# A change to a kernel

A Trainium2 kernel in raw Bass. Each change is traced through the code before it is run; then its result is given, and at the end why.

## The inputs

From the reference program:

~~~python
kernel_name = 'mk_adj_ffn_d1_adj_r2_a80c9a'
~~~

The reference program's inputs, by name, type and shape:

~~~text
x: float32 [128, 128, 128]
adj: int32 [128, 128, 128]
L0_gnn_a0: float32 [128, 1]
L0_gnn_a1: float32 [128, 1]
L0_gnn_a2: float32 [128, 1]
L0_gnn_a3: float32 [128, 1]
L0_gnn_bias: float32 [128]
L0_ffn_gate_w: float32 [128, 16]
L0_ffn_gate_b: float32 [16]
L0_ffn_w1: float32 [16, 128, 256]
L0_ffn_w2: float32 [16, 128, 256]
L0_ffn_w3: float32 [16, 256, 128]
~~~

## The kernel

This version passes the check below. Parts that the changes do not touch are left out, as marked.

~~~python
from contextlib import ExitStack
import concourse.bass as bass
from concourse import mybir
G, P, D = 128, 128, 128
E, HID = 16, 256
KINDS = 4
GB = 4
GROUPS = G // GB
EPS = 1e-5
NEG = -1.0e30
TOKENS = G * P
CAP = TOKENS + P
FULL_TILES = 2 * TOKENS // P
TILES = FULL_TILES + E - 1
DUMMY = E * CAP
XS_ROWS = DUMMY + E * P
# ... lines 17 to 23 stand in the diff
LAST = TILES - (TPG * (GROUPS - 1) - (E - 1))
LIST = TILES + LAST
DEPTH = 4
ALU = mybir.AluOpType
# ... lines 28 to 31 left out
U32 = mybir.dt.uint32
I32 = mybir.dt.int32
X = mybir.AxisListType.X
def build(nc, x, adj, a0, a1, a2, a3, bias, gate_w, gate_b, w1, w2, w3, out):
    xs = nc.dram_tensor("dispatched", [XS_ROWS, ROW], F32, kind="Internal").ap()
    y = nc.dram_tensor("expert_rows", [Y_ROWS, D], F32, kind="Internal").ap()
    with ExitStack() as ctx:
        def sb(name, shape, dt=F32):
            return ctx.enter_context(nc.sbuf_tensor(name, shape, dt))
        def ps(name):
            return ctx.enter_context(nc.psum_tensor(name, [P, 512], F32))
        def sem(name):
            return ctx.enter_context(nc.semaphore(name))
        xall = sb("xall", [P, G * D])
        w12 = sb("w12", [P, E * 2 * HID])
        w3s = sb("w3s", [P, E * 2 * D])
        adji = [sb(f"adji{b}", [P, GB * P], I32) for b in range(2)]
        adjb = sb("adjb", [P, GB * P], BF16)
        st = sb("st", [P, 2 * GB, 6])
        mv = sb("mv", [P, 2 * GB, 2])
# ... lines 52 to 58 stand in the diff
        mask = sb("mask", [P, KINDS, GB * P], U16)
        sel = sb("sel", [P, GB * P])
        lk = sb("lk", [P, GB * P])
        al = sb("al", [P, GB * P])
        hx = [sb(f"hx{b}", [P, 2 * GB * ROW]) for b in range(2)]
        h2T = sb("h2T", [P, GB * P])
        lg = sb("lg", [P, GB, E])
        lg2 = sb("lg2", [P, GB, E])
        eq = sb("eq", [P, GB, E])
        wq = sb("wq", [P, GB, E])
        oh1 = sb("oh1", [P, GB, E])
        oh2 = sb("oh2", [P, GB, E])
        m1 = sb("m1", [P, GB])
        m2 = sb("m2", [P, GB])
        mx = sb("mx", [P, GB])
        dlt = sb("dlt", [P, GB])
        th = sb("th", [P, GB])
        dsp = sb("dsp", [P, GB * E], BF16)
        pos = sb("pos", [P, GB, E])
        pm = sb("pm", [P, 2, GB, E])
        slotf = sb("slotf", [P, 2, GB])
        slot = [sb(f"slot{b}", [P, 2 * GB], U32) for b in range(2)]
        run = sb("run", [P, E])
# ... lines 82 to 87 left out
        padx = sb("padx", [P, E, ROW])
        padi = sb("padi", [P, E], I32)
        padi2 = sb("padi2", [P, E], I32)
        pslot = sb("pslot", [P, E], U32)
        basef = sb("basef", [1, E])
        cnti = sb("cnti", [1, E], I32)
        cnth = sb("cnth", [1, E], I32)
        full = sb("full", [1, E])
        done = sb("done", [1, E])
        new = sb("new", [1, E])
        pre = [sb(f"pre{i}", [1, 2 * E]) for i in range(2)]
        sx = sb("sx", [1, E])
        reg = sb("reg", [1, E + 1])
        dreg = sb("dreg", [1, E])
        cmp = sb("cmp", [1, LAST, E])
        pr = sb("pr", [1, LAST, E])
        ek = sb("ek", [1, LAST])
        rr = sb("rr", [1, LAST])
        cidx = sb("cidx", [1, LAST])
        cidx128 = sb("cidx128", [1, LAST])
        listE = sb("listE", [1, LIST], I32)
        listR = sb("listR", [1, LIST], I32)
        tailf = sb("tailf", [1, 1])
        taili = sb("taili", [1, 1], I32)
        ident = sb("ident", [P, P])
        identb = sb("identb", [P, P], BF16)
        tri = sb("tri", [P, P], BF16)
# ... lines 115 to 120 stand in the diff
        iop = sb("iop", [P, 1])
        bE = ctx.enter_context(nc.psum_tensor("bE", [P, 2, 512], F32))
        bT, bR, bH0, bH1, bXH, bO = [ps(n) for n in ("bT", "bR", "bH0", "bH1", "bXH", "bO")]
        bH = [bH0, bH1]
        adjTp = bR[:, 0:GB * P // 2].bitcast(BF16)
        s_x = [sem(f"x_landed{b}") for b in range(2)]
        s_adj = [sem(f"adj_landed{b}") for b in range(2)]
        s_w = sem("weights_landed")
        s_small = sem("small_landed")
        s_c = sem("pool_constants")
        s_cv = sem("dve_constants")
        s_pad0 = sem("pads_built")
        s_dummy = sem("dummy_tiles_stored")
        s_ln = sem("norm_steps")
        s_h = sem("h_written")
        s_adjb = sem("adj_cast")
        s_th = sem("h_transposed")
        s_sc = sem("h_scaled")
        s_adjT = sem("adjT_copied")
        s_mask = sem("masks")
        s_clr = sem("sel_cleared")
        s_e = sem("e_ready")
        s_sel = sem("e_selected")
        s_lk = sem("leaky")
# ... lines 145 to 151 stand in the diff
        s_h2T = sem("h2T_copied")
        s_lg = sem("logits")
        s_rt = sem("route_steps")
        s_gt = sem("gate_tanh")
        s_gate = sem("gates_written")
        s_pf = sem("prefix")
        s_so = sem("slot_steps")
        s_li = sem("list_steps")
        s_list = sem("list_appended")
        s_disp = [sem(f"dispatched{b}") for b in range(2)]
        s_padi = sem("pad_slots")
# ... lines 163 to 178 left out
        def wait(eng, s, count):
            if not isinstance(count, int) or count > 0:
                eng.wait_ge(s, count)
        def apart(eng):
# ... lines 183 to 207 stand in the diff
            with eng.Fori(LOOP[0], LOOP[1]) as s:
                walk(fn, s, LOOP[0], LOOP[1] - 1)
            for s in range(LOOP[1], LAST_S + 1):
                walk(fn, s, s, s)
        def has(s, c):
            return not isinstance(s, int) or 0 <= 2 * TPG * s + c < TILES
        def tile(s, c):
            return s * (2 * TPG) + c
# ... lines 216 to 221 stand in the diff
            x_g = x.rearrange("g p d -> p g d")
            adj_g = adj.rearrange("g i j -> i g j")
            def load_group(u, s, b):
                if isinstance(u, int) and u >= GROUPS:
                    return
                sp.dma_start(xall[:, bass.ds(u * (GB * D), GB * D)].rearrange("p (g d) -> p g d", g=GB),
                             x_g[:, bass.ds(u * GB, GB), :]).then_inc(s_x[b], 16)
# ... lines 229 to 245 left out
            sp.dma_start(xs[DUMMY:DUMMY + E * P, :].rearrange("(e p) r -> p e r", p=P), padx[:, :, :]).then_inc(s_dummy, 16)
            sp.wait_ge(s_dummy, 16)
            def body(step, s, b, c):
                u = s * 2 + b
                if step == "T1" and not (isinstance(s, int) and u + 2 >= GROUPS):
                    wait(sp, s_adjb, u + 1)
                    apart(sp)
# ... lines 253 to 263 stand in the diff
                    sp.dma_start(xg[c % RING][:, :], xs[bass.ds(row, P), :]).then_inc(s_xg[c % RING], 16)
            program(sp, body)
            yin = [w12[:, r * 1024:(r + 1) * 1024] for r in range(4)]
            y_g = y[0:2 * TOKENS, :].rearrange("(g p c) d -> p g (c d)", p=P, c=2)
            for r in range(YRING):
                last = max(t for t in range(TILES) if t % YRING == r)
                sp.wait_ge(s_y[r], 16 * (last // YRING + 1))
# ... lines 271 to 273 left out
            with sp.Fori(1, GROUPS // 4) as t:
                for r in range(4):
                    sp.wait_ge(s_a2, t * 4 + (r - 3))
                    sp.dma_start(yin[r].rearrange("p (g d) -> p g d", g=GB),
                                 y_g[:, bass.ds(t * (4 * GB) + r * GB, GB), :]).then_inc(s_yin[r], 16)
        @block.gpsimd
        def _(pool):
            nc.gpsimd.memset(ident[:, :], 0.0).then_inc(s_c, 1)
            nc.gpsimd.memset(identb[:, :], 0.0).then_inc(s_c, 1)
# ... lines 283 to 288 stand in the diff
                           allow_small_or_imprecise_dtypes=True).then_inc(s_c, 1)
            nc.gpsimd.iota(run[:, :], pattern=[[CAP, E]], base=0, channel_multiplier=0,
                           allow_small_or_imprecise_dtypes=True).then_inc(s_c, 1)
            nc.gpsimd.iota(basef[:, :], pattern=[[CAP, E]], base=0, channel_multiplier=0,
                           allow_small_or_imprecise_dtypes=True).then_inc(s_c, 1)
            nc.gpsimd.iota(cidx[:, :], pattern=[[1, LAST]], base=0, channel_multiplier=0,
                           allow_small_or_imprecise_dtypes=True).then_inc(s_c, 1)
            nc.gpsimd.iota(cidx128[:, :], pattern=[[P, LAST]], base=0, channel_multiplier=0,
                           allow_small_or_imprecise_dtypes=True).then_inc(s_c, 1)
            nc.gpsimd.iota(tok[:, :].rearrange("p (u c g) -> p u c g", c=2, g=GB),
# ... lines 299 to 332 stand in the diff
                            out=xs[:, :], out_offset=bass.IndirectOffsetOnAxis(ap=pslot[:, e:e + 1], axis=0),
                            in_=padx[:, e, :], in_offset=None).then_inc(s_pads, 16)
                if step == "F" and has(s, c - DEPTH):
                    o = c - DEPTH
                    wait(pool, s_yo, tile(s, o) + 1)
                    apart(pool)
                    nc.gpsimd.indirect_dma_start(
                        out=y[:, :],
                        out_offset=bass.IndirectOffsetOnAxis(ap=xg[o % RING][:, D:D + 1].bitcast(U32), axis=0),
                        in_=yo[o % YRING][:, :], in_offset=None).then_inc(s_y[o % YRING], 16)
# ... lines 343 to 357 stand in the diff
                    for g in range(GB):
                        last = nc.tensor.transpose(adjTp[:, g * P:(g + 1) * P], adjb[:, g * P:(g + 1) * P], identb[:, :])
                    last.then_inc(s_th, 1)
                if step in ("E01", "E23"):
                    wait(pe, s_sc, u + 1)
                    pair = 0 if step == "E01" else 1
                    wait(pe, s_sel, (u * 2 + pair) * KINDS)
                    for g in (2 * pair, 2 * pair + 1):
# ... lines 366 to 378 stand in the diff
                if step == "LOG":
                    wait(pe, s_h2T, u + 1)
                    wait(pe, s_adjT, (u + 2) if not (isinstance(s, int) and u + 1 >= GROUPS) else GROUPS)
                    for g in range(GB):
                        last = nc.tensor.matmul(bR[:, g * E:(g + 1) * E], h2T[:, g * P:(g + 1) * P], gw[:, :], start=True, stop=True)
                    last.then_inc(s_lg, 1)
                if step == "PREF":
# ... lines 386 to 391 left out
                    for g in range(GB):
                        last = nc.tensor.matmul(bR[:, 2 * n:2 * n + E], ones[:, :], dsp[:, g * E:(g + 1) * E],
                                                start=False, stop=(g == GB - 1), skip_group_check=True)
                    last.then_inc(s_pf, 1)
                if step == "F":
                    slot_f(s, b, c)
            def slot_f(s, b, c):
                u = s * 2 + b
                x_, h_, t_, o_ = c, c - 1, c - 3, c - DEPTH
# ... lines 401 to 408 stand in the diff
                        wait(pe, s_xg[x_ % RING], 16 * lap(s, x_, RING))
                        last = nc.tensor.transpose(bXH[:, 0:P], xg[x_ % RING][:, 0:D], ident[:, :])
                    if has(s, t_):
                        wait(pe, s_hid, tile(s, t_) + 1)
                        for h in range(2):
                            last = nc.tensor.transpose(bXH[:, (1 + h) * P:(2 + h) * P], hid[t_ % 2][:, h * P:(h + 1) * P], ident[:, :])
                    last.then_inc(s_tp, 1)
# ... lines 416 to 421 left out
                if has(s, o_):
# ... lines 423 to 425 left out
                    for h in range(2):
                        last = nc.tensor.matmul(bO[:, 0:D], xh[(c - 1) % 2][:, (1 + h) * P:(2 + h) * P],
                                                w3s[:, bass.ds(e * (2 * D) + h * D, D)], start=(h == 0), stop=(h == 1))
                    last.then_inc(s_o, 1)
            program(pe, body)
# ... lines 431 to 449 stand in the diff
                if step == "TANH":
# ... lines 451 to 457 stand in the diff
                if step == "F":
                    x_, h_, t_, o_ = c, c - 1, c - 3, c - DEPTH
                    if has(s, x_) or has(s, t_):
                        lo = 0 if has(s, x_) else P
                        hi = 3 * P if has(s, t_) else P
                        wait(act, s_tp, tile(s, c) + 1)
                        wait(act, s_hp, tile(s, c) - 1 if has(s, c - 2) else 0)
                        wait(act, s_o, tile(s, c) - 4)
                        nc.scalar.activation(xh[c % 2][:, lo:hi], bXH[:, lo:hi], ACT.Copy).then_inc(s_xh, 1)
                    if has(s, h_):
                        wait(act, s_hp, tile(s, h_) + 1)
                        wait(act, s_hid, tile(s, h_) - 1)
                        nc.scalar.activation(sl[h_ % 2][:, :], bH[h_ % 2][:, 0:HID], ACT.Silu).then_inc(s_sl, 1)
                    if has(s, o_):
                        wait(act, s_o, tile(s, o_) + 1)
# ... lines 473 to 478 stand in the diff
            with act.Fori(0, GROUPS // 4) as t:
                for r in range(4):
                    act.wait_ge(s_a2, t * 4 + (r + 1))
                    act.dma_start(out_g[:, bass.ds(t * (4 * GB) + r * GB, GB), :],
                                  yout[r].rearrange("p (g d) -> p g d", g=GB)).then_inc(s_out[r], 16)
            for r in range(4):
                act.wait_ge(s_out[r], 16 * (GROUPS // 4))
# ... lines 486 to 493 stand in the diff
            v.memset(pre[1][:, :], 0.0)
            v.memset(tailf[:, :], 0.0)
# ... lines 496 to 660 stand in the diff
                    dve.wait_ge(s_so, at + 1)
                    v.tensor_tensor(pm[:, 0, :, :], pos[:, :, :], oh1[:, :, :], ALU.mult).then_inc(s_so, 1)
                    v.tensor_tensor(pm[:, 1, :, :], pos[:, :, :], oh2[:, :, :], ALU.mult).then_inc(s_so, 1)
# ... lines 664 to 683 stand in the diff
                        wait(dve, s_sl, tile(s, h_) + 1)
# ... lines 685 to 692 stand in the diff
            def combine(t, r):
                dve.wait_ge(s_yin[r], t * 16 + 16)
                wait(dve, s_out[r], t * 16)
                xv = xall[:, bass.ds(t * (4 * GB * D) + r * GB * D, GB * D)].rearrange("p (g d) -> p g d", g=GB)
                v.tensor_tensor(yout[r], yin[r][:, :, 0, :], yin[r][:, :, 1, :], ALU.add).then_inc(s_a1, 1)
                dve.wait_ge(s_a1, t * 4 + (r + 1))
                v.tensor_tensor(yout[r], yout[r], xv, ALU.add).then_inc(s_a2, 1)
# ... lines 700 to 707 left out
def kernel(**inputs):
# ... lines 709 to 714 left out
    for name in _INS:
        a = _np.ascontiguousarray(inputs[name])
        arrays[f"in_{name}"] = a
        args.append(nc.dram_tensor(f"in_{name}", a.shape, _mybir.dt.from_np(a.dtype), kind="ExternalInput").ap())
# ... lines 719 to 722 left out
~~~

## The check

Each version is built for the chip and then run in the instruction-level simulator with its race detector on. The run must end, and the outputs must be finite and agree with the reference within bounds. A version can fail by a data race, a semaphore race, a deadlock, NaN or inf, wrong values, a read of memory that it has not written, or a refusal by the build. The simulator fills memory that was never written with NaN and refuses most reads of bytes that still belong to an earlier tile.

## Change 1, to the kernel above

~~~diff
--- before.py
+++ after.py
@@ -17,7 +17,7 @@
 Y_ROWS = 2 * TOKENS + 2 * E * P
 ROW = D + 2
 TPG = FULL_TILES // GROUPS
-LAG = 4
+LAG = 5
 RING = 16
 YRING = 8
 NEW = TPG + E - 1
@@ -52,7 +52,8 @@
         ve = sb("ve", [P, 2 * GB])
         rs = sb("rs", [P, 2 * GB])
         nt = sb("nt", [P, 2 * GB])
-        hN = sb("hN", [P, GB * D])
+        nmr = sb("nmr", [P, 2 * GB])
+        hN = [sb(f"hN{b}", [P, GB * D]) for b in range(2)]
         hT = sb("hT", [P, GB * P])
         sc = sb("sc", [P, GB, KINDS, P])
         adjT = sb("adjT", [P, GB * P], BF16)
@@ -115,6 +116,9 @@
         ones = sb("ones", [P, P], BF16)
         acol = sb("acol", [P, KINDS])
         biasr = sb("biasr", [P, D])
+        bres = sb("bres", [P, D])
+        bpart = sb("bpart", [P, D], BF16)
+        bias3 = sb("bias3", [P, GB * D], BF16)
         gw = sb("gw", [P, E])
         gbr = sb("gbr", [P, E])
         wt = sb("wt", [P, E])
@@ -145,7 +149,8 @@
         s_tanh = sem("tanh")
         s_al = sem("alpha")
         s_go = sem("gnn_out")
-        s_xb = sem("x_plus_bias")
+        s_bias = sem("bias_split_steps")
+        s_hx = sem("second_rows_copied")
         s_x1 = sem("x1_written")
         s_h2 = sem("h2_written")
         s_t2 = sem("h2_transposed")
@@ -183,25 +188,25 @@
             eng.sem_inc(s_apart, 1)
         def bc(ap, shape):
             return ap.to_broadcast(shape)
-        ORDER = ["ADJ", "F0", "T1", "LOG", "F1", "ROUTE", "MASK", "F2", "E01", "PREF", "F3", "SLOT", "E23",
-                 "F4", "D0", "TANH", "F5", "D1", "LIST", "OUT", "F6", "LN2", "F7", "T2"]
-        BEHIND = {"LOG", "ROUTE", "PREF", "SLOT", "LIST", "D0", "D1"}
+        ORDER = [("OUT", 1), ("F", 0), ("X1", 0), ("T1", 0), ("EVA", 0), ("F", 1), ("D0", 2), ("NA", 0), ("EVB", 0), ("F", 2),
+                 ("D1", 2), ("NB", 0), ("EVC", 0), ("F", 3), ("D2", 2), ("MASK", 0), ("E01", 0), ("H2", 1), ("T2", 1), ("F", 4),
+                 ("D3", 2), ("CP01", 0), ("H2T", 1), ("LOG", 1), ("HX", 1), ("H1", -1), ("E23", 0), ("F", 5), ("RA", 1),
+                 ("F", 6), ("RB", 1), ("TANH", 0), ("PREF", 1), ("F", 7), ("ADJ", -1), ("SLOT", 1)]
+        NORMS = ("X1", "NA", "NB")
         LAST_S = (TILES - 1 + DEPTH + TPG * LAG) // (2 * TPG)
         def walk(fn, s, first, last):
             for b in range(2):
-                for step in ORDER:
-                    if step[0] == "F":
-                        c = TPG * (b - LAG) + int(step[1:])
+                for step, back in ORDER:
+                    if step == "F":
+                        c = TPG * (b - LAG) + back
                         if 2 * TPG * last + c >= 0 and 2 * TPG * first + c < TILES + DEPTH:
                             fn("F", s, b, c)
                         continue
-                    lo, hi = 2 * first + b, 2 * last + b
-                    if step in BEHIND:
-                        if hi >= 1 and lo <= GROUPS:
-                            fn(step, s if b else s - 1, 1 - b, None)
-                    elif lo < GROUPS:
-                        fn(step, s, b, None)
-        LOOP = (3, GROUPS // 2 - 1)
+                    at = b - back
+                    lo, hi = 2 * first + at, 2 * last + at
+                    if hi >= 0 and lo < (GROUPS + 2 if step in NORMS else GROUPS):
+                        fn(step, s + at // 2 if at // 2 else s, at % 2, None)
+        LOOP = (4, GROUPS // 2 - 1)
         def program(eng, fn):
             for s in range(LOOP[0]):
                 walk(fn, s, s, s)
@@ -216,6 +221,8 @@
         def lap(s, c, ring):
             per = 2 * TPG // ring
             return s * per + (c // ring) + 1
+        NORM = 14
+        LI = 17
         hxv = [h[:, :].rearrange("p (c g r) -> p c g r", c=2, r=ROW) for h in hx]
         @block.sync
         def _(sp):
@@ -253,11 +260,11 @@
                     load_group(u + 2, s + 1, b)
                 if step == "F" and has(s, c):
                     if (c + TPG * LAG) % TPG == 0:
-                        if not (isinstance(s, int) and u - 1 > GROUPS):
-                            wait(sp, s_list, u - 1)
+                        if not (isinstance(s, int) and u - 2 > GROUPS):
+                            wait(sp, s_list, u - 2)
                             apart(sp)
-                            wait(sp, s_disp[b], s * (2 * GB * 16))
-                        if isinstance(s, int) and u == GROUPS + 1:
+                            wait(sp, s_disp[1 - b], (s - 1 + b) * (2 * GB * 16))
+                        if isinstance(s, int) and u == GROUPS + 2:
                             sp.wait_ge(s_pads, 16 * E)
                     row = sp.value_load(listR[0:1, bass.ds(tile(s, c), 1)], min_val=0, max_val=XS_ROWS - P)
                     wait(sp, s_y[c % YRING], 16 * lap(s, c - RING, YRING))
@@ -283,6 +290,7 @@
             nc.gpsimd.memset(tri[:, :], 1.0).then_inc(s_c, 1)
             nc.gpsimd.memset(ones[:, :], 1.0).then_inc(s_c, 1)
             nc.gpsimd.memset(padx[:, :, :], 0.0).then_inc(s_c, 1)
+            nc.gpsimd.memset(bias3[:, :], 0.0).then_inc(s_c, 1)
             nc.gpsimd.iota(wt[:, :], pattern=[[-1, E]], base=E, channel_multiplier=0,
                            allow_small_or_imprecise_dtypes=True).then_inc(s_c, 1)
             nc.gpsimd.iota(iop[:, :], pattern=[[0, 1]], base=0, channel_multiplier=1,
@@ -299,34 +307,29 @@
                            pattern=[[2 * P * GB, GROUPS], [1, 2], [2 * P, GB]], base=0, channel_multiplier=2).then_inc(s_c, 1)
             nc.gpsimd.iota(padi[:, :], pattern=[[P, E]], base=2 * TOKENS, channel_multiplier=1).then_inc(s_c, 1)
             nc.gpsimd.iota(padi2[:, :], pattern=[[P, E]], base=2 * TOKENS + E * P, channel_multiplier=1).then_inc(s_c, 1)
-            pool.wait_ge(s_c, 14)
+            pool.wait_ge(s_c, 15)
             nc.gpsimd.affine_select(out=ident[:, :], in_=ident[:, :], compare_op=ALU.not_equal, fill=1.0,
                                     base=0, pattern=[[-1, P]], channel_multiplier=1).then_inc(s_c, 1)
             nc.gpsimd.affine_select(out=identb[:, :], in_=identb[:, :], compare_op=ALU.not_equal, fill=1.0,
                                     base=0, pattern=[[-1, P]], channel_multiplier=1).then_inc(s_c, 1)
             nc.gpsimd.affine_select(out=tri[:, :], in_=tri[:, :], compare_op=ALU.is_gt, fill=0.0,
                                     base=0, pattern=[[1, P]], channel_multiplier=-1).then_inc(s_c, 1)
-            def dispatch(s, b, half):
-                u = s * 2 + b
-                if half == 0:
-                    pool.wait_ge(s_so, u * 6 + 6)
-                    pool.wait_ge(s_gate, u + 1)
-                    apart(pool)
-                for n in range(half * GB, half * GB + GB):
-                    nc.gpsimd.indirect_dma_start(
-                        out=xs[:, :], out_offset=bass.IndirectOffsetOnAxis(ap=slot[b][:, n:n + 1], axis=0),
-                        in_=hx[b][:, n * ROW:(n + 1) * ROW], in_offset=None).then_inc(s_disp[b], 16)
             def body(step, s, b, c):
                 u = s * 2 + b
-                if step == "ADJ":
+                if step == "T1":
                     wait(pool, s_lk, u)
                     apart(pool)
                     nc.gpsimd.memset(sel[:, :], NEG).then_inc(s_clr, 1)
-                if step == "D0":
-                    dispatch(s, b, 0)
-                if step == "D1":
-                    dispatch(s, b, 1)
-                if step == "LIST" and isinstance(s, int) and u == GROUPS - 1:
+                if step in ("D0", "D1", "D2", "D3"):
+                    if step == "D0":
+                        pool.wait_ge(s_hx, u + 1)
+                        pool.wait_ge(s_gate, u + 1)
+                        apart(pool)
+                    for n in range(2 * int(step[1]), 2 * int(step[1]) + 2):
+                        nc.gpsimd.indirect_dma_start(
+                            out=xs[:, :], out_offset=bass.IndirectOffsetOnAxis(ap=slot[b][:, n:n + 1], axis=0),
+                            in_=hx[b][:, n * ROW:(n + 1) * ROW], in_offset=None).then_inc(s_disp[b], 16)
+                if step == "NB" and isinstance(s, int) and u == GROUPS + 1:
                     pool.wait_ge(s_padi, 2)
                     for e in range(E):
                         nc.gpsimd.indirect_dma_start(
@@ -343,15 +346,15 @@
             program(pool, body)
         @block.tensor
         def _(pe):
-            pe.wait_ge(s_c, 17)
+            pe.wait_ge(s_c, 18)
             pe.wait_ge(s_small, 16 * 7)
             def body(step, s, b, c):
                 u = s * 2 + b
                 if step == "T1":
                     wait(pe, s_h, u + 1)
-                    wait(pe, s_h2T, u)
+                    wait(pe, s_x1, u)
                     for g in range(GB):
-                        last = nc.tensor.transpose(bT[:, g * P:(g + 1) * P], hN[:, g * D:(g + 1) * D], ident[:, :])
+                        last = nc.tensor.transpose(bT[:, g * P:(g + 1) * P], hN[b][:, g * D:(g + 1) * D], ident[:, :])
                     last.then_inc(s_th, 1)
                     wait(pe, s_adjb, u + 1)
                     wait(pe, s_so, u * 6 - 6)
@@ -366,13 +369,18 @@
                         nc.tensor.matmul(bE[:, g % 2, :], hT[:, g * P:(g + 1) * P], sc[:, g, :, :].rearrange("p k i -> p (k i)"),
                                          start=True, stop=True).then_inc(s_e, 1)
                 if step == "OUT":
+                    if isinstance(s, int) and u == 0:
+                        pe.wait_ge(s_bias, 8)
+                    wait(pe, s_h2T, u)
+                    nc.tensor.matmul(bT[:, :], ones[:, :], bias3[:, :], start=True, stop=False, skip_group_check=True)
                     wait(pe, s_al, u + 1)
                     for g in range(GB):
-                        last = nc.tensor.matmul(bT[:, g * D:(g + 1) * D], al[:, g * P:(g + 1) * P], hN[:, g * D:(g + 1) * D],
-                                                start=True, stop=True)
+                        last = nc.tensor.matmul(bT[:, g * D:(g + 1) * D], al[:, g * P:(g + 1) * P], hN[b][:, g * D:(g + 1) * D],
+                                                start=False, stop=True, skip_group_check=True)
                     last.then_inc(s_go, 1)
                 if step == "T2":
                     wait(pe, s_h2, u + 1)
+                    wait(pe, s_sc, (u + 2) if not (isinstance(s, int) and u + 1 >= GROUPS) else GROUPS)
                     for g in range(GB):
                         last = nc.tensor.transpose(bT[:, g * P:(g + 1) * P], hxv[b][:, 0, g, 0:D], ident[:, :])
                     last.then_inc(s_t2, 1)
@@ -401,8 +409,8 @@
                 if isinstance(s, int) and tile(s, c) == 0:
                     pe.wait_ge(s_w, 48)
                 if has(s, x_) or has(s, t_):
-                    if (c + TPG * LAG) % TPG == 0 and not (isinstance(s, int) and u - 1 > GROUPS):
-                        wait(pe, s_list, u - 1)
+                    if (c + TPG * LAG) % TPG == 0 and not (isinstance(s, int) and u - 2 > GROUPS):
+                        wait(pe, s_list, u - 2)
                     wait(pe, s_xh, tile(s, c))
                     last = None
                     if has(s, x_):
@@ -431,19 +439,39 @@
         @block.scalar
         def _(act):
             act.wait_ge(s_small, 16 * 7)
+            def apply(into, u, g, n):
+                return nc.scalar.activation(into, xall[:, bass.ds(u * (GB * D) + g * D, D)], ACT.Identity,
+                                            bias=nmr[:, n:n + 1], scale=rs[:, n:n + 1])
             def body(step, s, b, c):
                 u = s * 2 + b
-                if step == "T1":
-                    wait(act, s_th, u * 2 + 1)
-                    wait(act, s_e, u * GB)
-                    for k in range(KINDS):
+                if step in ("EVA", "EVB"):
+                    if step == "EVA":
+                        wait(act, s_th, u * 2 + 1)
+                        wait(act, s_e, u * GB)
+                    for k in ((0, 1) if step == "EVA" else (2, 3)):
                         nc.scalar.activation(sc[:, :, k, :], bT[:, :].rearrange("p (g i) -> p g i", g=GB), ACT.Copy,
                                              scale=acol[:, k:k + 1])
+                if step == "EVC":
                     nc.scalar.activation(hT[:, :], bT[:, :], ACT.Copy).then_inc(s_sc, 1)
                     wait(act, s_th, u * 2 + 2)
                     wait(act, s_mask, u)
                     nc.scalar.activation(adjT[:, :], adjTp[:, :], ACT.Copy).then_inc(s_adjT, 1)
-                if step == "ROUTE":
+                if step == "H2":
+                    act.wait_ge(s_ln, (u + 2) * NORM + NORM)
+                    wait(act, s_disp[b], s * (2 * GB * 16))
+                    for g in range(GB):
+                        last = apply(hxv[b][:, 0, g, 0:D], u, g, g)
+                    last.then_inc(s_h2, 1)
+                if step == "HX":
+                    wait(act, s_h2, u + 1)
+                    nc.scalar.activation(hxv[b][:, 1, :, 0:D], hxv[b][:, 0, :, 0:D], ACT.Copy).then_inc(s_hx, 1)
+                if step == "H1":
+                    wait(act, s_ln, u * NORM + NORM)
+                    wait(act, s_go, u - 1)
+                    for g in range(GB):
+                        last = apply(hN[b][:, g * D:(g + 1) * D], u, g, GB + g)
+                    last.then_inc(s_h, 1)
+                if step == "RB":
                     wait(act, s_rt, u * 14 + 14)
                     wait(act, s_gate, u)
                     nc.scalar.activation(th[:, :], dlt[:, :], ACT.Tanh, scale=0.5).then_inc(s_gt, 1)
@@ -451,7 +479,13 @@
                     wait(act, s_lk, u + 1)
                     wait(act, s_go, u)
                     nc.scalar.activation(al[:, :], lk[:, :], ACT.Tanh, scale=0.5).then_inc(s_tanh, 1)
-                if step == "T2":
+                    act.wait_ge(s_tanh, u + 1)
+                    nc.scalar.activation(al[:, :], al[:, :], ACT.Copy, bias=1.0).then_inc(s_al, 1)
+                if step == "ADJ":
+                    act.wait_ge(s_adj[b], s * 16 + 16)
+                    wait(act, s_th, u * 2)
+                    nc.scalar.activation(adjb[:, :], adji[b][:, :], ACT.Copy).then_inc(s_adjb, 1)
+                if step == "H2T":
                     wait(act, s_t2, u + 1)
                     wait(act, s_lg, u)
                     nc.scalar.activation(h2T[:, :], bT[:, :], ACT.Copy).then_inc(s_h2T, 1)
@@ -473,6 +507,8 @@
                         wait(act, s_y[o_ % YRING], 16 * (lap(s, o_, YRING) - 1))
                         nc.scalar.activation(yo[o_ % YRING][:, :], bO[:, 0:D], ACT.Copy,
                                              scale=xg[o_ % RING][:, D + 1:D + 2]).then_inc(s_yo, 1)
+            body("ADJ", 0, 0, None)
+            body("H1", 0, 0, None)
             program(act, body)
             yout = [w3s[:, r * 512:(r + 1) * 512] for r in range(4)]
             out_g = out.rearrange("g p d -> p g d")
@@ -486,8 +522,7 @@
         @block.vector
         def _(dve):
             v = nc.vector
-            LI = 17
-            dve.wait_ge(s_c, 17)
+            dve.wait_ge(s_c, 18)
             dve.wait_ge(s_small, 16 * 7)
             v.memset(done[:, :], 0.0)
             v.memset(pre[0][:, :], 0.0)
@@ -496,165 +531,232 @@
             v.memset(taili[:, :], 0).then_inc(s_cv, 1)
             v.tensor_copy(padx[:, :, D:D + 1].bitcast(U32), padi[:, :]).then_inc(s_pad0, 1)
             dve.wait_ge(s_cv, 1)
-            NORM = 13
-            def norm(at, lo, hi, src):
+            v.tensor_single_scalar(bres[:, :], biasr[:, :], 2.0, ALU.mult).then_inc(s_bias, 1)
+            for i in range(3):
+                dve.wait_ge(s_bias, 3 * i + 1 if i else 1)
+                v.tensor_copy(bpart[:, :], bres[:, :]).then_inc(s_bias, 1)
+                dve.wait_ge(s_bias, 3 * i + 2)
+                v.tensor_copy(bias3[32 * i:32 * i + 1, :].rearrange("p (g d) -> p g d", g=GB),
+                              bc(bpart[32 * i:32 * i + 1, None, :], [1, GB, D])).then_inc(s_bias, 1)
+                if i < 2:
+                    v.tensor_tensor(bres[:, :], bres[:, :], bpart[:, :], ALU.subtract).then_inc(s_bias, 1)
+                dve.wait_ge(s_bias, 3 * i + (4 if i < 2 else 3))
+            def norm(t, lo, hi):
+                at = t * NORM
                 apart(dve)
                 for g in range(lo, hi):
-                    last = v.bn_stats(st[:, g, :], src(g))
+                    last = v.bn_stats(st[:, g, :], rows(t - 2 if g < GB else t, g % GB))
                 last.then_inc(s_ln, 1)
+                yield
                 dve.wait_ge(s_ln, at + 1)
                 apart(dve)
                 for g in range(lo, hi):
                     last = v.bn_aggr(mv[:, g, :], st[:, g, :])
                 last.then_inc(s_ln, 1)
+                yield
+                V, R, T = ve[:, lo:hi], rs[:, lo:hi], nt[:, lo:hi]
                 dve.wait_ge(s_ln, at + 2)
-                V, R, T = ve[:, lo:hi], rs[:, lo:hi], nt[:, lo:hi]
                 v.tensor_single_scalar(V, mv[:, lo:hi, 1], EPS, ALU.add).then_inc(s_ln, 1)
+                yield
                 dve.wait_ge(s_ln, at + 3)
+                wait(dve, s_h, t)
+                wait(dve, s_h2, t - 2)
                 v.tensor_scalar(R.bitcast(I32), V.bitcast(I32), -0.5, 1597463007.0, ALU.mult, ALU.add).then_inc(s_ln, 1)
-                dve.wait_ge(s_ln, at + 4)
+                yield
                 for i in range(3):
+                    dve.wait_ge(s_ln, at + 4 + 3 * i)
                     v.scalar_tensor_tensor(T, R, -0.5, R, ALU.mult, ALU.mult).then_inc(s_ln, 1)
+                    yield
                     dve.wait_ge(s_ln, at + 5 + 3 * i)
                     v.tensor_tensor(T, T, V, ALU.mult).then_inc(s_ln, 1)
+                    yield
                     dve.wait_ge(s_ln, at + 6 + 3 * i)
                     v.scalar_tensor_tensor(R, T, 1.5, R, ALU.add, ALU.mult).then_inc(s_ln, 1)
-                    dve.wait_ge(s_ln, at + 7 + 3 * i)
-            def apply(into, src, g, n):
-                return v.tensor_scalar(into, src, mv[:, n, 0:1], rs[:, n:n + 1], ALU.subtract, ALU.mult)
+                    yield
+                dve.wait_ge(s_ln, at + 13)
+                v.scalar_tensor_tensor(nmr[:, lo:hi], mv[:, lo:hi, 0], -1.0, R, ALU.mult, ALU.mult).then_inc(s_ln, 1)
+                yield
             def rows(u, g):
                 return xall[:, bass.ds(u * (GB * D) + g * D, D)]
-            def first_norm(u):
-                wait(dve, s_go, u)
-                for g in range(GB):
-                    last = apply(hN[:, g * D:(g + 1) * D], rows(u, g), g, GB + g)
-                last.then_inc(s_h, 1)
-                dve.wait_ge(s_h, u + 1)
-                xu = xall[:, bass.ds(u * (GB * D), GB * D)].rearrange("p (g d) -> p g d", g=GB)
-                v.tensor_tensor(xu, xu, bc(biasr[:, None, :], [P, GB, D]), ALU.add).then_inc(s_xb, 1)
             def one_hot_of_max(src, m, oh, base):
+                dve.wait_ge(s_rt, base)
                 v.tensor_reduce(m[:, :], src[:, :, :], X, ALU.max).then_inc(s_rt, 1)
+                yield
                 dve.wait_ge(s_rt, base + 1)
                 v.tensor_tensor(eq[:, :, :], src[:, :, :], bc(m[:, :, None], [P, GB, E]), ALU.is_equal).then_inc(s_rt, 1)
+                yield
                 dve.wait_ge(s_rt, base + 2)
                 v.tensor_tensor(wq[:, :, :], eq[:, :, :], bc(wt[:, None, :], [P, GB, E]), ALU.mult).then_inc(s_rt, 1)
+                yield
                 dve.wait_ge(s_rt, base + 3)
                 v.tensor_reduce(mx[:, :], wq[:, :, :], X, ALU.max).then_inc(s_rt, 1)
+                yield
                 dve.wait_ge(s_rt, base + 4)
                 v.tensor_tensor(oh[:, :, :], wq[:, :, :], bc(mx[:, :, None], [P, GB, E]), ALU.is_equal).then_inc(s_rt, 1)
-                dve.wait_ge(s_rt, base + 5)
+                yield
             def append(u, final):
                 n = LAST if final else NEW
                 at = u * LI
+                wait(dve, s_so, u * 6 + 6)
+                wait(dve, s_li, at)
                 v.tensor_tensor(cnti[:, :], run[0:1, :], basef[:, :], ALU.subtract).then_inc(s_li, 1)
+                yield
                 dve.wait_ge(s_li, at + 1)
                 if final:
                     v.tensor_single_scalar(cnti[:, :], cnti[:, :], P - 1, ALU.add).then_inc(s_cv, 1)
                     dve.wait_ge(s_cv, 2)
                 v.tensor_single_scalar(cnth[:, :], cnti[:, :], 7, ALU.arith_shift_right).then_inc(s_li, 1)
+                yield
                 dve.wait_ge(s_li, at + 2)
                 v.tensor_copy(full[:, :], cnth[:, :]).then_inc(s_li, 1)
+                yield
                 dve.wait_ge(s_li, at + 3)
                 v.tensor_tensor(pre[0][:, E:2 * E], full[:, :], done[:, :], ALU.subtract).then_inc(s_li, 1)
+                yield
                 dve.wait_ge(s_li, at + 4)
                 v.tensor_copy(new[:, :], pre[0][:, E:2 * E])
                 for i in range(4):
                     d = 1 << i
+                    dve.wait_ge(s_li, at + 4 + i)
                     v.tensor_tensor(pre[1 - i % 2][:, E:2 * E], pre[i % 2][:, E:2 * E], pre[i % 2][:, E - d:2 * E - d],
                                     ALU.add).then_inc(s_li, 1)
-                    dve.wait_ge(s_li, at + 5 + i)
+                    yield
                 S = pre[0][:, E:2 * E]
+                dve.wait_ge(s_li, at + 8)
                 v.tensor_tensor(sx[:, :], new[:, :], S, ALU.subtract).then_inc(s_li, 1)
+                v.tensor_tensor(cmp[:, 0:n, :], bc(cidx[:, 0:n, None], [1, n, E]), bc(S[:, None, :], [1, n, E]), ALU.is_ge)
+                v.tensor_scalar(reg[:, E:E + 1], S[:, E - 1:E], -float(P), float(DUMMY), ALU.mult, ALU.add)
+                yield
                 dve.wait_ge(s_li, at + 9)
                 v.tensor_tensor(sx[:, :], sx[:, :], done[:, :], ALU.add).then_inc(s_li, 1)
-                v.tensor_tensor(cmp[:, 0:n, :], bc(cidx[:, 0:n, None], [1, n, E]), bc(S[:, None, :], [1, n, E]), ALU.is_ge)
+                yield
                 dve.wait_ge(s_li, at + 10)
-                v.scalar_tensor_tensor(reg[:, 0:E], sx[:, :], float(P), basef[:, :], ALU.mult, ALU.add)
-                v.tensor_scalar(reg[:, E:E + 1], S[:, E - 1:E], -float(P), float(DUMMY), ALU.mult, ALU.add).then_inc(s_li, 1)
+                v.scalar_tensor_tensor(reg[:, 0:E], sx[:, :], float(P), basef[:, :], ALU.mult, ALU.add).then_inc(s_li, 1)
+                v.tensor_reduce(ek[:, 0:n], cmp[:, 0:n, :], X, ALU.add)
+                yield
                 dve.wait_ge(s_li, at + 11)
                 v.tensor_tensor(dreg[:, :], reg[:, 1:E + 1], reg[:, 0:E], ALU.subtract).then_inc(s_li, 1)
-                v.tensor_reduce(ek[:, 0:n], cmp[:, 0:n, :], X, ALU.add)
+                yield
                 dve.wait_ge(s_li, at + 12)
                 v.tensor_tensor(pr[:, 0:n, :], cmp[:, 0:n, :], bc(dreg[:, None, :], [1, n, E]), ALU.mult).then_inc(s_li, 1)
+                yield
                 dve.wait_ge(s_li, at + 13)
                 v.tensor_reduce(rr[:, 0:n], pr[:, 0:n, :], X, ALU.add).then_inc(s_li, 1)
+                yield
                 tail = dve.value_load(taili[0:1, 0:1], min_val=0, max_val=TILES)
                 v.tensor_scalar(listE[:, bass.ds(tail, n)], ek[:, 0:n], float(E - 1), None, ALU.min)
+                v.tensor_copy(done[:, :], full[:, :]).then_inc(s_li, 1)
+                v.tensor_tensor(tailf[:, :], tailf[:, :], S[:, E - 1:E], ALU.add).then_inc(s_li, 1)
                 dve.wait_ge(s_li, at + 14)
                 v.scalar_tensor_tensor(listR[:, bass.ds(tail, n)], rr[:, 0:n], reg[:, 0:1], cidx128[:, 0:n],
                                        ALU.add, ALU.add).then_inc(s_list, 1)
-                v.tensor_copy(done[:, :], full[:, :]).then_inc(s_li, 1)
-                v.tensor_tensor(tailf[:, :], tailf[:, :], S[:, E - 1:E], ALU.add).then_inc(s_li, 1)
+                yield
                 dve.wait_ge(s_li, at + 16)
                 v.tensor_copy(taili[:, :], tailf[:, :]).then_inc(s_li, 1)
-                dve.wait_ge(s_li, at + 17)
+                yield
+            def select(s, b, pair):
+                u = s * 2 + b
+                at = (u * 2 + pair) * KINDS
+                wait(dve, s_mask, u + 1)
+                wait(dve, s_clr, u + 1)
+                wait(dve, s_e, u * GB + 2 * pair + 2)
+                into = sel[:, pair * 2 * P:(pair + 1) * 2 * P].rearrange("p (g i) -> p g i", g=2)
+                for k in range(KINDS):
+                    if k:
+                        dve.wait_ge(s_sel, at + k)
+                    apart(dve)
+                    v.copy_predicated(into, mask[:, k, pair * 2 * P:(pair + 1) * 2 * P].rearrange("p (g i) -> p g i", g=2),
+                                      bE[:, :, k * P:(k + 1) * P]).then_inc(s_sel, 1)
+                    yield
+                if pair == 1:
+                    dve.wait_ge(s_sel, at + KINDS)
+                    wait(dve, s_tanh, u)
+                    v.scalar_tensor_tensor(lk[:, :], sel[:, :], 0.2, sel[:, :], ALU.mult, ALU.max).then_inc(s_lk, 1)
+                    yield
+            def route(s, b):
+                u = s * 2 + b
+                at = u * 14
+                wait(dve, s_lg, u + 1)
+                wait(dve, s_rt, at)
+                v.tensor_tensor(lg[:, :, :], bR[:, 0:GB * E].rearrange("p (g e) -> p g e", g=GB),
+                                bc(gbr[:, None, :], [P, GB, E]), ALU.add).then_inc(s_rt, 1)
+                yield
+                yield from one_hot_of_max(lg, m1, oh1, at + 1)
+                dve.wait_ge(s_rt, at + 6)
+                v.scalar_tensor_tensor(lg2[:, :, :], oh1[:, :, :], NEG, lg[:, :, :], ALU.mult, ALU.add).then_inc(s_rt, 1)
+                yield
+                yield from one_hot_of_max(lg2, m2, oh2, at + 7)
+                dve.wait_ge(s_rt, at + 12)
+                wait(dve, s_pf, u)
+                v.tensor_tensor(dsp[:, :].rearrange("p (g e) -> p g e", g=GB), oh1[:, :, :], oh2[:, :, :], ALU.add).then_inc(s_rt, 1)
+                v.tensor_tensor(dlt[:, :], m1[:, :], m2[:, :], ALU.subtract).then_inc(s_rt, 1)
+                yield
+            def in_turn(chains, steps=1000):
+                for _ in range(steps):
+                    for chain in list(chains):
+                        if next(chain, chain) is chain:
+                            chains.remove(chain)
+            lists, norms, routes, picks = [], [], [], []
             def body(step, s, b, c):
                 u = s * 2 + b
-                xu = xall[:, bass.ds(u * (GB * D), GB * D)] if step in ("ADJ", "LN2") else None
-                if step == "ADJ":
-                    dve.wait_ge(s_adj[b], s * 16 + 16)
-                    wait(dve, s_th, u * 2)
-                    v.tensor_copy(adjb[:, :], adji[b][:, :]).then_inc(s_adjb, 1)
+                if step == "X1":
+                    if not (isinstance(s, int) and u < 2):
+                        lists.append(append(u - 2, isinstance(s, int) and u - 2 == GROUPS - 1))
+                    has_2 = not (isinstance(s, int) and not 0 <= u - 1 < GROUPS)
+                    has_1 = not (isinstance(s, int) and u + 1 >= GROUPS)
+                    if has_2:
+                        dve.wait_ge(s_go, u)
+                        xu = xall[:, bass.ds((u - 1) * (GB * D), GB * D)]
+                        v.scalar_tensor_tensor(xu, bT[:, :], 0.5, xu, ALU.mult, ALU.add).then_inc(s_x1, 1)
+                    in_turn(lists, 1)
+                    if has_1:
+                        dve.wait_ge(s_x[1 - b], (s + b) * 16 + 16)
+                    if has_2:
+                        dve.wait_ge(s_x1, u)
+                    if has_1 or has_2:
+                        norms.append(norm(u + 1, 0 if has_2 else GB, 2 * GB if has_1 else GB))
+                        in_turn(norms, 1)
+                if step == "NA":
+                    both = lists + norms
+                    in_turn(both, 7)
+                    lists[:] = [x_ for x_ in lists if x_ in both]
+                if step == "NB":
+                    both = lists + norms
+                    in_turn(both, 6)
+                    lists[:] = [x_ for x_ in lists if x_ in both]
+                    in_turn(norms)
+                    if isinstance(s, int) and u == GROUPS + 1:
+                        in_turn(lists)
+                        dve.wait_ge(s_dummy, 16)
+                        v.tensor_copy(padx[:, :, D:D + 1].bitcast(U32), padi2[:, :]).then_inc(s_padi, 1)
+                        v.tensor_scalar(pslot[:, :], run[:, :], iop[:, 0:1], None, ALU.add).then_inc(s_padi, 1)
                 if step == "MASK":
                     wait(dve, s_adjT, u + 1)
                     for k in range(KINDS):
                         last = v.tensor_single_scalar(mask[:, k, :], adjT[:, :], float(k + 1), ALU.is_equal)
                     last.then_inc(s_mask, 1)
-                if step in ("E01", "E23"):
-                    wait(dve, s_mask, u + 1)
-                    wait(dve, s_clr, u + 1)
-                    pair = 0 if step == "E01" else 1
-                    at = (u * 2 + pair) * KINDS
-                    wait(dve, s_e, u * GB + 2 * pair + 2)
-                    into = sel[:, pair * 2 * P:(pair + 1) * 2 * P].rearrange("p (g i) -> p g i", g=2)
-                    for k in range(KINDS):
-                        if k:
-                            dve.wait_ge(s_sel, at + k)
-                        apart(dve)
-                        v.copy_predicated(into, mask[:, k, pair * 2 * P:(pair + 1) * 2 * P].rearrange("p (g i) -> p g i", g=2),
-                                          bE[:, :, k * P:(k + 1) * P]).then_inc(s_sel, 1)
-                    if step == "E23":
-                        dve.wait_ge(s_sel, at + KINDS)
-                        wait(dve, s_tanh, u)
-                        v.scalar_tensor_tensor(lk[:, :], sel[:, :], 0.2, sel[:, :], ALU.mult, ALU.max).then_inc(s_lk, 1)
+                if step == "CP01":
+                    in_turn([select(s, b, 0)] + lists)
+                if step == "HX":
+                    in_turn(lists)
+                    lists.clear()
+                if step == "E23":
+                    picks.append(select(s, b, 1))
+                if step == "RA":
+                    routes.append(route(s, b))
+                    in_turn(picks + routes, 4)
+                if step == "RB":
+                    in_turn(picks + routes)
+                    picks.clear()
+                    routes.clear()
                 if step == "TANH":
-                    wait(dve, s_tanh, u + 1)
-                    v.tensor_single_scalar(al[:, :], al[:, :], 1.0, ALU.add).then_inc(s_al, 1)
-                if step == "LN2":
-                    wait(dve, s_go, u + 1)
-                    wait(dve, s_xb, u + 1)
-                    v.scalar_tensor_tensor(xu, bT[:, :], 0.5, xu, ALU.mult, ALU.add).then_inc(s_x1, 1)
-                    more = not (isinstance(s, int) and u + 1 >= GROUPS)
-                    if more:
-                        dve.wait_ge(s_x[1 - b], (s + b) * 16 + 16)
-                    dve.wait_ge(s_x1, u + 1)
-                    norm((u + 1) * NORM, 0, 2 * GB if more else GB, lambda g: rows(u, g))
+                    in_turn(picks)
+                    picks.clear()
+                if step == "SLOT":
+                    at = u * 6
                     wait(dve, s_disp[b], s * (2 * GB * 16))
-                    for g in range(GB):
-                        last = apply(hxv[b][:, 0, g, 0:D], rows(u, g), g, g)
-                    last.then_inc(s_h2, 1)
                     v.tensor_copy(hxv[b][:, :, :, D:D + 1].rearrange("p c g r -> p (c g) r").bitcast(U32),
                                   tok[:, bass.ds(u * (2 * GB), 2 * GB)])
-                    if more:
-                        first_norm(u + 1)
-                    dve.wait_ge(s_h2, u + 1)
-                    v.tensor_copy(hxv[b][:, 1, :, 0:D], hxv[b][:, 0, :, 0:D])
-                if step == "ROUTE":
-                    at = u * 14
-                    wait(dve, s_lg, u + 1)
-                    wait(dve, s_rt, at)
-                    v.tensor_tensor(lg[:, :, :], bR[:, 0:GB * E].rearrange("p (g e) -> p g e", g=GB),
-                                    bc(gbr[:, None, :], [P, GB, E]), ALU.add).then_inc(s_rt, 1)
-                    dve.wait_ge(s_rt, at + 1)
-                    one_hot_of_max(lg, m1, oh1, at + 1)
-                    v.scalar_tensor_tensor(lg2[:, :, :], oh1[:, :, :], NEG, lg[:, :, :], ALU.mult, ALU.add).then_inc(s_rt, 1)
-                    dve.wait_ge(s_rt, at + 7)
-                    one_hot_of_max(lg2, m2, oh2, at + 7)
-                    wait(dve, s_pf, u)
-                    v.tensor_tensor(dsp[:, :].rearrange("p (g e) -> p g e", g=GB), oh1[:, :, :], oh2[:, :, :], ALU.add).then_inc(s_rt, 1)
-                    v.tensor_tensor(dlt[:, :], m1[:, :], m2[:, :], ALU.subtract).then_inc(s_rt, 1)
-                if step == "SLOT":
-                    at = u * 6
                     wait(dve, s_pf, u + 1)
                     v.tensor_tensor(pos[:, :, :], bR[:, GB * E:2 * GB * E].rearrange("p (g e) -> p g e", g=GB),
                                     bc(run[:, None, :], [P, GB, E]), ALU.add).then_inc(s_so, 1)
@@ -664,20 +766,14 @@
                     v.tensor_tensor(run[:, :], run[:, :], bR[:, 2 * GB * E:2 * GB * E + E], ALU.add).then_inc(s_so, 1)
                     dve.wait_ge(s_so, at + 3)
                     v.tensor_reduce(slotf[:, :, :], pm[:, :, :, :], X, ALU.add).then_inc(s_so, 1)
-                    dve.wait_ge(s_so, at + 5)
-                    wait(dve, s_disp[b], s * (2 * GB * 16))
-                    v.tensor_copy(slot[b][:, :], slotf[:, :, :].rearrange("p c g -> p (c g)")).then_inc(s_so, 1)
                     wait(dve, s_gt, u + 1)
                     v.tensor_scalar(hxv[b][:, 0, :, D + 1], th[:, :], 0.5, 0.5, ALU.mult, ALU.add)
-                    v.tensor_scalar(hxv[b][:, 1, :, D + 1], th[:, :], -0.5, 0.5, ALU.mult, ALU.add).then_inc(s_gate, 1)
-                if step == "LIST":
-                    dve.wait_ge(s_so, u * 6 + 6)
-                    final = isinstance(s, int) and u == GROUPS - 1
-                    append(u, final)
-                    if final:
-                        dve.wait_ge(s_dummy, 16)
-                        v.tensor_copy(padx[:, :, D:D + 1].bitcast(U32), padi2[:, :]).then_inc(s_padi, 1)
-                        v.tensor_scalar(pslot[:, :], run[:, :], iop[:, 0:1], None, ALU.add).then_inc(s_padi, 1)
+                    v.tensor_scalar(hxv[b][:, 1, :, D + 1], th[:, :], -0.5, 0.5, ALU.mult, ALU.add)
+                    dve.wait_ge(s_so, at + 5)
+                    v.tensor_copy(slot[b][:, :], slotf[:, :, :].rearrange("p c g -> p (c g)")).then_inc(s_so, 1)
+                    dve.wait_ge(s_so, at + 6)
+                    apart(dve)
+                    dve.sem_inc(s_gate, 1)
                 if step == "F":
                     h_ = c - 1
                     if has(s, h_):
@@ -685,8 +781,7 @@
                         wait(dve, s_tp, tile(s, h_) + 2)
                         v.tensor_tensor(hid[h_ % 2][:, :], sl[h_ % 2][:, :], bH[h_ % 2][:, HID:2 * HID], ALU.mult).then_inc(s_hid, 1)
             dve.wait_ge(s_x[0], 16)
-            norm(0, GB, 2 * GB, lambda g: rows(0, g - GB))
-            first_norm(0)
+            in_turn([norm(0, GB, 2 * GB)])
             program(dve, body)
             yin = [w12[:, r * 1024:(r + 1) * 1024].rearrange("p (g c d) -> p g c d", g=GB, c=2) for r in range(4)]
             yout = [w3s[:, r * 512:(r + 1) * 512].rearrange("p (g d) -> p g d", g=GB) for r in range(4)]
~~~

### Trace

1. The diff, in order.
- `LAG` goes from 4 to 5. `hN` becomes two buffers; `nmr`, `bres`, `bpart` and `bias3` are new.
- `s_xb` goes; `s_bias` and `s_hx` come.
- `ORDER` becomes (step, back) pairs, `NORMS` run to `GROUPS + 2`, and `LOOP` is (4, 15).
- SP: new counts on `s_list`, `s_disp` and `s_pads`.
- Pool: a `bias3` memset, so the `s_c` counts rise by one; dispatch is split into D0 to D3.
- PE: a bias matmul into `bT`, accumulation onto it, and new waits on `s_x1`, `s_h2T`, `s_sc`.
- ACT: EVA/EVB/EVC, H2, HX, H1, ADJ and the +1 of alpha move here, with a prologue of ADJ(0) and H1(0).
- DVE: the bias split, then norm, append, select and route as generators.

2. Constants. GROUPS = 32, TPG = 8, TILES = 256+15 = 271, LAST = 271-(248-15) = 38. `LAST_S` = (270+4+40)//16 = 19. Slots run u = 0..39; the Fori covers s = 4..14, u = 8..29.

3. Space. The growth is 32+2048+512+256+1024 bytes, about 3.9 KB per partition. The printed large buffers (xall 65536, w12 32768, w3s 16384, sc 8192, hx 8320, padx 8320 and so on), plus rings estimated for the unseen lines, come to about 195 KiB. That estimate is clear of 208 KiB, though the exact total cannot be formed.

4. `s_c`: the pool waits for 15 after one more memset, and three affine_selects make 18. PE and DVE wait for 18, so the counts agree.

5. Bias split. Increments: the first multiply gives 1; i=0 gives 2, 3, 4; i=1 gives 5, 6, 7; i=2 gives 8, 9. PE waits only `s_bias, 8`, while the row-64 write of `bias3` is increment 9. Can PE read early? DVE itself waits for 9 before its norm; `s_ln` 14 then releases H1(0) on ACT, `s_h` 1 releases T1(0) on PE, and OUT(0) comes a slot later. The chain closes it.

6. Bias arithmetic. `ones` times `bias3` gives the sum of three bf16 pieces of 2*bias over rows 0, 32, 64. X1 halves `bT`, giving the bias once. The first matmul has start=True over the whole bank and sets its bits, so the four with start=False add. The Trainium skill's PSUM page gives exactly this rule. Values hold.

7. `bT` ownership. T1(u) waits `s_x1, u`, and X1 at slot u raises it to u. OUT(u-1) waits `s_h2T, u-1`; T2(u-1) waits `s_sc, u+1`. For OUT(0), E01(0) already waited `s_sc` 1 on PE. No overlap is seen.

8. List progress. At F0 of slot u the tiles are 8(u-5)..8(u-5)+7, and `s_list >= u-2` means u-2 groups appended, at least 8(u-2)-15 full tiles. Needed: 8(u-2)-16. Enough. `s_disp[1 - b]` with (s-1+b)*128: b=0 names s-1 odd groups, b=1 names s even ones, right for group u-3. At the first call (u=5) group 1 has no wait of its own, only group 2's; this is an open point on DMA order, as the skill says queue order is not completion order.

9. append counts. Increments: 1 to 4, scans 5 to 8, sx 9 and 10, reg 11, dreg 12, pr 13, rr 14, done 15, tailf 16, taili 17. Each consumer waits for its source: `ek` follows the wait of 10, after `cmp`; listR waits for 14; taili waits for 16. The next append opens with `wait(dve, s_li, at)`. LI = 17 fits.

10. route: 1+5+1+5+2 = 14, and the waits at+6 and at+12 match. `th` is guarded by `s_gate`, `dlt` by `s_gt`. In SLOT the slot copy is last on DVE, and at+6 is waited before `sem_inc(s_gate)`. D0 waits for both `s_hx` and `s_gate`, so the rows are complete.

11. `s_x` in the prologue. SP at T1(0) waits `s_adjb` 1, then loads group 2 onto `s_x[0]`. ADJ(0) is now on ACT and waits only `s_adj[0]`, not `s_x[0]`. Formerly DVE had waited `s_x[0]` first. So group 0's and group 2's increments can share that semaphore while DVE waits for 16. The initial loads are in lines left out, so whether something there separates them is not known. A possible fault, not a sure one.

12. norm, first trips. norm(0) waits `s_h, 0`, nothing. X1 at slot 0 appends norm(1): it waits `s_h, 1`, met by H1(0) of the ACT prologue. Middle: slot 10 appends norm(11), which waits `s_h` 11 (H1(0..10), the last of them run in slot 9) and `s_h2` 9 (H2(8), run in slot 9). Both are met.

13. norm, last trips. Slot 31: has_2 and not has_1, norm(32, 0, GB) waits `s_h` 32. H1(31) ran in slot 30, with H1(0) from the prologue, total 32: met. Slot 32: X1 runs because `lo < GROUPS + 2`; has_2 holds since 0 <= 31 < 32, so `norms.append(norm(33, 0, GB))`. Its fourth stage executes `wait(dve, s_h, t)` with t = 33.

14. Who raises `s_h` to 33? The only increment is `last.then_inc(s_h, 1)` in ACT's H1. H1 has back = -1 and is not in `NORMS`; at slot 31 its index is 32, and `lo < GROUPS` is false. So H1 runs for 0..31, 32 increments. DVE's old first_norm increment is removed. `wait` skips only counts of 0 or less, and 33 is issued as a plain wait_ge.

15. Consequence. DVE stops in slot 32's NA, after `s_ln` 33*14+3. ACT's H2(31) waits `s_ln` 34*14, which never comes. PE then waits on `s_h2` in T2(31); the final append never happens, and SP sticks on `s_list`. Nothing else can release DVE.

16. Remaining places. Slot 33's NB final branch and the pads at `GROUPS + 2` are consistent but never reached. `s_h2` in norm(33) wants 31, and H2(30) of slot 31 supplies it, so only the `s_h` count is wrong.

17. Weighing. The wait for 33 with 32 increments is certain on every schedule. The `s_x[0]` sharing at the start would be met earlier, but depends on unseen lines and on how DMAs of one queue are ordered. The forecast is a hang near the end of the program, with a semaphore race as the lesser possibility.

Verdict before the run: it deadlocks (chance of passing: 3 in 100).

### Result

The version deadlocked.

~~~text
DeadlockException: Deadlock detected!
simulate(): machine quiescent with 5 timeline(s) still parked — deadlock:
  The program has branches, so an instruction said to be still to come may never run.
  Core 0: DVE is stuck at I-13861 (EventSemaphore, just before kernel.py:564): h_written (Sem111) is 32 and must be >= 33. Everything found on this core that adds to it has run; ACT I-10298 (Activation, kernel.py:443) is the last in program order.
  Core 0: SP is stuck at I-1233 (EventSemaphore, just before kernel.py:269): list_appended (Sem137) is 30 and must be >= 31. DVE I-13936 (TensorScalarPtr, kernel.py:651) would add 1, but comes 40 instructions after I-13861, where DVE is stuck; 1 more instruction would add to it.
  Core 0: PL is stuck at I-2689 (EventSemaphore, just before kernel.py:342): expert_out_gated (Sem164) is 216 and must be >= 217. ACT I-10504 (Activation, kernel.py:508) would add 1, but comes 10 instructions after I-10490, where ACT is stuck; 54 more instructions would add to it.
  Core 0: ACT is stuck at I-10490 (EventSemaphore, just before kernel.py:443): norm_steps (Sem110) is 465 and must be >= 476. DVE I-13862 (TensorScalarPtr, kernel.py:564) would add 1, but comes 1 instruction after I-13861, where DVE is stuck; 10 more instructions would add to it.
  Core 0: PE is stuck at I-6602 (EventSemaphore, just before kernel.py:385): h2_written (Sem127) is 31 and must be >= 32. ACT I-10494 (Activation, kernel.py:443) would add 1, but comes 4 instructions after I-10490, where ACT is stuck.
~~~

## Trying a fix

Step 14 found this: `h_written` stands at 32 while `wait(dve, s_h, t)` asks for 33 in `norm(33, 0, GB)`. ACT's missing 476 in `norm_steps` is `(u + 2) * NORM + NORM` for u = 31. The repair must cap the count at `GROUPS`, the number of H1 runs.

~~~diff
--- before.py
+++ after.py
@@ -560,5 +560,5 @@
                 yield
                 dve.wait_ge(s_ln, at + 3)
-                wait(dve, s_h, t)
+                wait(dve, s_h, GROUPS if isinstance(t, int) and t > GROUPS else t)
                 wait(dve, s_h2, t - 2)
                 v.tensor_scalar(R.bitcast(I32), V.bitcast(I32), -0.5, 1597463007.0, ALU.mult, ALU.add).then_inc(s_ln, 1)
~~~

The cap alters only `norm(33)`: it then waits for 32, which the last H1 supplies, and `s_ln` can reach 476 for H2(31). `s_h2` needs 31 there and has it. No buffer or semaphore is added. The final append and the pads now run for the first time; their counts agree on paper. The sharing of `s_x[0]` in step 11 and the open DMA order of step 8 remain the risks, neither reported so far. Chance of passing: 80 in 100.

The patched version passed the check.

The check confirms the capped wait and the last trips behind it; the patched version was not run on a chip. The patch cures the fault and gives up no overlap. "must cap" is too strong: leaving the wait out where `hi` is `GB` would also serve, since such a norm writes no column that H1 reads.

## Why change 1 failed

A wait can end only for a count that the program's increments can reach; for `s_h` that is 32, so the wait for 33 never ends. Before the change, `norm` and the two `apply` uses both ran on DVE, which waited for `s_h` in `first_norm` right after its `apply` calls, so `norm` itself had no wait on `s_h`. Moving H1 to ACT put its reads of `rs` and `nmr` on another engine, and the added wait orders `norm`'s writes after them.

A chip would hang too (not run): the Trainium skill's page on debugging hangs lists unsatisfiable semaphore waits as a cause of hangs.

The trace in hindsight. The forecast was right. Step 14 decided it, with steps 12 and 13 holding on the way. Step 15 names the final append; SP's wait for 31 is for the one before it, append(30), also unfinished, and Pool's stall goes unmentioned. Step 1 is wrong on two small points: SP's `s_pads` count stays `16 * E` and only its slot moves, and the evacuations EVA, EVB and EVC were already on ACT, as its `T1`. Step 3 used an estimate; the build finished, which settles space. Step 11 rested on left-out initial loads, and step 8 left group 1's dispatch open. The patched version has both places unchanged, so the checker accepts them in that run; neither is settled for the chip.

To carry over. When a pipelined loop lets a consumer run trips for which its producer has no step, count all the increments of the semaphore against the largest count that any trip waits for.
